# A change to a kernel

A Trainium2 kernel in Tile for eight cores. Each change is traced through the code before it is run; then its result is given, and at the end why.

## The reference

~~~python
import numpy as np
import jax
import jax.numpy as jnp
def _softmax(x, axis=-1):
    return jax.nn.softmax(x, axis=axis)
def _gelu(x):
    return jax.nn.gelu(x, approximate=True)
def _silu(x):
    return jax.nn.silu(x)
def _sigmoid(x):
    return jax.nn.sigmoid(x)
def _layernorm(x, axis=-1, eps=1e-05):
    m = jnp.mean(x, axis=axis, keepdims=True)
    v = jnp.var(x, axis=axis, keepdims=True)
    return (x - m) / jnp.sqrt(v + eps)
def _scatter_add(tgt, idx, src, axis=0):
    return tgt.at[idx].add(src)
def _segment_sum(src, seg, n):
    return jax.ops.segment_sum(src, seg, n)
kernel_name = 'mk_rec_standalone_d1_rec_r8_f1486a'
def setup_float32(seed: int=0):
    np.random.seed(seed)
    _w = jnp.asarray
    def _rec_inputs():
        import jax
        import jax.numpy as jnp
        _rk = jax.random.key(0)
        r_feature = -0.0002422 + 0.999987 * jax.random.normal(jax.random.fold_in(_rk, 1), (2048, 200, 64), jnp.float32)
        return r_feature
    r_feature = _rec_inputs()
    def _L0_rec_setup():
        import jax, jax.numpy as jnp
        import numpy as np
        B, F, E = (256, 200, 64)
        key = jax.random.key(0)
        k1, k2 = jax.random.split(key)
        feature = jax.random.normal(k1, (B, F, E), dtype=jnp.float32)
        weight = 0.01 * jax.random.normal(k2, (F, E, E), dtype=jnp.float32)
        return {'feature': feature, 'weight': weight}
    _L0_rec_all = _L0_rec_setup()
    _L0_rec_in = {k: v for k, v in _L0_rec_all.items() if k in ('weight',)}
    del _L0_rec_all
    return {'r_feature': r_feature, 'L0_rec_weight': _L0_rec_in['weight']}
def reference_float32(r_feature, L0_rec_weight):
    import jax
    import jax.numpy as jnp
    def _L0_rec_ref(feature, weight):
        import jax, jax.numpy as jnp
        import numpy as np
        B, F, E = (256, 200, 64)
        bilinear = jnp.einsum('bie,ied->bid', feature, weight)
        out = jnp.einsum('bid,bjd->bij', bilinear, feature)
        return out
    y = _L0_rec_ref(r_feature, L0_rec_weight)
    return y
_drawn_inputs = setup_float32
def setup_float32(seed=0):
    import zlib
    import numpy as np
    out = dict(_drawn_inputs(seed))
    spreads = {}
    factors = {}
    for name, (base, spread) in spreads.items():
        noise = np.random.default_rng([zlib.crc32(name.encode()), seed]).standard_normal(out[name].shape)
        drawn = base * np.exp(spread * noise) if base else spread * noise
        out[name] = jnp.asarray(drawn.astype(out[name].dtype))
    for name, factor in factors.items():
        out[name] = (out[name] * factor).astype(out[name].dtype)
    return out
def setup_inputs():
    return {k: jnp.asarray(v).astype(jnp.bfloat16) for k, v in setup_float32(0).items()}
def reference(**inputs):
    out = reference_float32(**{k: v.astype(jnp.float32) for k, v in inputs.items()})
    return jax.tree.map(lambda v: v.astype(jnp.bfloat16), out)
~~~

## The kernel

This version passes the check below.

~~~python
import concourse.bass as bass
from concourse import mybir
from concourse.libnrt import (
    PhysicalAddress,
    get_dma_mask_from_physical,
    logical_to_physical_core_id,
)
BF16 = mybir.dt.bfloat16
F32 = mybir.dt.float32
B, F, E = 2048, 200, 64
NM = F // 2
NS = 7
PB = 4
C0 = 8
NQ, QB = 4, 2
C1 = 24
B0 = 8 * C0
BASE = 8 * (C0 + C1)
R0, R1 = C0 // PB, (C0 + C1) // PB
NR = R1 + (B - BASE) // (NS * PB)
C = 32
NPART = 4
PM = NM // NPART
D = 4
NENG = 8
NF = 3
NT = 2
NO = 6
CREDIT_INC = 2
def input_shard_spec():
    return {}
def low_bits(mask, n):
    out = 0
    for b in range(16):
        if mask >> b & 1 and n:
            out |= 1 << b
            n -= 1
    assert n == 0
    return out
def t_groups(c):
    n = max(2, -(-25 // (1024 // (4 * c))))
    return [(25 * x // n, 25 * (x + 1) // n) for x in range(n)]
def row_chunks(c):
    n = -(-NM // (512 // c))
    return [(NM * x // n, NM * (x + 1) // n) for x in range(n)]
def kernel(tc, ins, outs):
    nc = tc.nc
    f, w, out = ins["r_feature"], ins["L0_rec_weight"], outs[0]
    sp, pe, act, dve, gps = nc.sync, nc.tensor, nc.scalar, nc.vector, nc.gpsimd
    engs = [(act, act.copy), (dve, dve.tensor_copy)]
    with tc.sbuf_pool(name="sb", bufs=1) as pool, tc.psum_pool(name="ps", bufs=1) as pp:
        recv = [pool.tile([NM, NS, PB * 2 * F], BF16, name=f"recv{i}") for i in range(D)]
        ident = pool.tile([128, 128], BF16, name="ident")
        warm = pool.tile([1, 8], BF16, name="warm")
        w2 = [pool.tile([128, PM, 128], BF16, name=f"w2_{i}") for i in range(NPART)]
        fb = [pool.tile([128, 25, 128], BF16, name=f"fb{i}") for i in range(NF)]
        tb = [pool.tile([128, 32, NM], BF16, name=f"tb{i}") for i in range(NT)]
        gb = [pool.tile([128, 2, 32, NM], BF16, name=f"gb{i}") for i in range(NT)]
        gq = [pool.tile([128, 2, C0, 32], BF16, name=f"gq{i}") for i in range(2)]
        ob = [pool.tile([NM, PB * 2 * F], BF16, name=f"ob{i}") for i in range(NO)]
        oq = [pool.tile([128, QB * 2 * F], BF16, name=f"oq{i}") for i in range(NPART)]
        tp = [pp.tile([128, 1024], BF16, name=f"tp{i}") for i in range(2)]
        gp = [pp.tile([128, 512], F32, name=f"gp{i}") for i in range(2)]
        op = [pp.tile([128, 2, 512], F32, name=f"op{i}") for i in range(2)]
        sent = [tc.alloc_semaphore(f"sent{i}") for i in range(NO)]
        sentq = tc.alloc_semaphore("sentq")
        def w_load(part, h, eng=sp):
            src = w[:, :, :].rearrange("(m h) e d -> h e m d", h=2)
            return eng.dma_start(
                out=w2[part][64 * h : 64 * h + 64, :, 0:64], in_=src[h, :, part * PM : (part + 1) * PM, :]
            )
        def w_dup(part):
            return dve.tensor_copy(out=w2[part][:, :, 64:128], in_=w2[part][:, :, 0:64])
        def mm_T(s, c, n, x0, x1):
            for x in range(x0, x1):
                last = pe.transpose(
                    tp[n % 2][:, (x - x0) * 4 * c : (x - x0 + 1) * 4 * c], fb[s % NF][0 : 4 * c, x, :], ident[0 : 4 * c, 0 : 4 * c]
                )
            return last
        def ev_T(s, c, n, x0, x1):
            dst = tb[s % NT][:, 0:c, :].rearrange("p b (g x) -> p (b g) x", g=4)[:, :, x0:x1]
            src = tp[n % 2][:, 0 : (x1 - x0) * 4 * c].rearrange("p (x c) -> p c x", c=4 * c)
            return engs[n % 2][1](out=dst, in_=src)
        def mm_G(s, c, m0, m1, h):
            for m in range(m0, m1):
                last = pe.matmul(
                    gp[h][:, (m - m0) * c : (m - m0 + 1) * c],
                    lhsT=w2[m // PM][64 * h : 64 * h + 64, m % PM, :],
                    rhs=tb[s % NT][64 * h : 64 * h + 64, 0:c, m],
                    start=True, stop=True,
                )
            return last
        def ev_G(c, m0, m1, h, dst):
            src = gp[h][:, 0 : (m1 - m0) * c].rearrange("p (m b) -> p b m", b=c)
            return engs[h][1](out=dst, in_=src)
        def mm_O(s, z):
            for x in range(2):
                b = 2 * z + x
                for h in range(2):
                    for j in range(2):
                        last = pe.matmul(
                            op[z % 2][0:NM, j, x * F + h * NM : x * F + (h + 1) * NM],
                            lhsT=gb[s % NT][64 * j : 64 * j + 64, h, b, :],
                            rhs=tb[s % NT][64 * j : 64 * j + 64, b, :],
                            start=True, stop=True,
                        )
            return last
        def mm_Q(part):
            for x in range(QB):
                for h in range(2):
                    for j in range(2):
                        for k in range(NQ):
                            last = pe.matmul(
                                op[part % 2][32 * k : 32 * k + 32, j, x * F + h * NM : x * F + (h + 1) * NM],
                                lhsT=gq[part % 2][64 * j : 64 * j + 64, h, QB * k + x, :],
                                rhs=tb[0][64 * j : 64 * j + 64, QB * k + x, :],
                                start=True, stop=True,
                            )
            return last
        def ev_Q(part, j):
            dst = oq[part][:, :].rearrange("p (q j) -> p j q", j=2)[:, j, :]
            return engs[j][1](out=dst, in_=op[part % 2][:, j, 0 : QB * F])
        def ev_O(v, z, n):
            zz = z % 2
            dst = ob[v % NO][0:n, 4 * F * zz : 4 * F * (zz + 1)].rearrange("p (q j) -> p j q", j=2)
            return engs[zz][1](out=dst, in_=op[zz][0:n, :, 0 : 2 * F])
        def arms():
            for arm in gps.switch_core_id(n=128):
                rank = arm.logical % 8
                if rank == 0:
                    continue
                home = logical_to_physical_core_id(arm.logical - rank, arm.node_id_4)
                to = PhysicalAddress.from_phys(home, node_id=arm.node_id_4)
                mask = low_bits(get_dma_mask_from_physical(int(arm) % 128, home), NENG)
                def send(to_ap, from_ap, sem, local):
                    gps.remote_dma(
                        to_ap, from_ap, remote_sem=sem, local_sem=local,
                        pid=to.pnc, routing_id=to.rid, dma_engine_mask=mask,
                    )
                gps.remote_dma_hostgen_rebase()
                yield rank, send
        def piece(rank, send, u, arr, credit):
            v = u - R0
            if u >= D:
                gps.wait_ge(credit[u % D], CREDIT_INC * (u // D))
            send(recv[u % D][:, rank - 1, :], ob[v % NO][0:NM, :], arr[u % D], sent[v % NO])
        one_fld = [tc.alloc_semaphore(f"fa{i}") for i in range(2)]
        wld = [tc.alloc_semaphore(f"wld{i}") for i in range(NPART)]
        wdup = tc.alloc_semaphore("wdup")
        inig = tc.alloc_semaphore("inig")
        iniv = tc.alloc_semaphore("iniv")
        pT1 = tc.alloc_semaphore("pT1")
        eT1 = [tc.alloc_semaphore("eT1a"), tc.alloc_semaphore("eT1v")]
        pG1 = [tc.alloc_semaphore("pG10"), tc.alloc_semaphore("pG11")]
        eG1 = [tc.alloc_semaphore("eG1a"), tc.alloc_semaphore("eG1v")]
        pO1 = tc.alloc_semaphore("pO1")
        doq = [tc.alloc_semaphore(f"doq{i}") for i in range(NPART)]
        dob = [tc.alloc_semaphore(f"dob{i}") for i in range(NO)]
        none = tc.alloc_semaphore("none")
        fin1 = tc.alloc_semaphore("fin1")
        assert R1 - R0 == NO
        def first_steps(arr0, arr, credit):
            gps.sem_inc(none, 1)
            w_load(0, 0, act).then_inc(wld[0], 16)
            dve.memset(warm[:], 0.0).then_inc(iniv, 1)
            act.wait_ge(iniv, 1)
            act.copy(out=warm[:], in_=warm[:])
            pid = nc.partition_id()
            def load(s, lo, hi, c):
                sp.dma_start(
                    out=fb[s][0 : 4 * c, :, :],
                    in_=f[lo:hi, :, :].rearrange("(u r b) (g x) e -> u r b g (x e)", r=8, b=PB, g=4)[
                        :, bass.ds(pid, 1), :, :, :
                    ],
                ).then_inc(one_fld[s], 16)
            load(0, 0, B0, C0)
            w_load(0, 1).then_inc(wld[0], 16)
            for part in range(1, NPART):
                for h in range(2):
                    w_load(part, h).then_inc(wld[part], 16)
            sp.wait_ge(doq[0], 2)
            load(1, B0, BASE, C1)
            gps.memset(ident[:], 0.0).then_inc(inig, 1)
            gps.wait_ge(inig, 1)
            gps.affine_select(
                out=ident[:], in_=ident[:], compare_op=mybir.AluOpType.not_equal, fill=1.0,
                base=0, pattern=[[-1, 128]], channel_multiplier=1,
            ).then_inc(inig, 1)
            for one in gq:
                dve.memset(one[:], 0.0).then_inc(iniv, 1)
            t0, t1 = t_groups(C0), t_groups(C1)
            n0, n1 = len(t0), len(t0) + len(t1)
            pe.wait_ge(inig, 2)
            n = 0
            for s, c, groups in ((0, C0, t0), (1, C1, t1)):
                pe.wait_ge(one_fld[s], 16)
                for x0, x1 in groups:
                    if n >= 2:
                        pe.wait_ge(eT1[n % 2], n // 2)
                    mm_T(s, c, n, x0, x1).then_inc(pT1, 1)
                    n += 1
                for x in range(2):
                    pe.wait_ge(eT1[x], (n + 1 - x) // 2)
                if s == 0:
                    for part in range(NPART):
                        pe.wait_ge(wdup, part + 1)
                        for h in range(2):
                            if part:
                                pe.wait_ge(eG1[h], part)
                            mm_G(0, C0, part * PM, (part + 1) * PM, h).then_inc(pG1[h], 1)
                        for h in range(2):
                            pe.wait_ge(eG1[h], part + 1)
                        if part >= 2:
                            pe.wait_ge(doq[part - 2], 2)
                        mm_Q(part).then_inc(pO1, 1)
            g = NPART
            for m0, m1 in row_chunks(C1):
                for h in range(2):
                    pe.wait_ge(eG1[h], g)
                    mm_G(1, C1, m0, m1, h).then_inc(pG1[h], 1)
                g += 1
            for h in range(2):
                pe.wait_ge(eG1[h], g)
            for part in (NPART - 2, NPART - 1):
                pe.wait_ge(doq[part], 2)
            for z in range(C1 // 2):
                if z >= 2 and z % 2 == 0:
                    pe.wait_ge(dob[z // 2 - 1], 2)
                mm_O(1, z).then_inc(pO1, 1)
            pe.wait_ge(dob[NO - 1], 2)
            pe.sem_inc(fin1, 1)
            def do_T(s, c, groups, n):
                for x0, x1 in groups:
                    eng = engs[n % 2][0]
                    eng.wait_ge(pT1, n + 1)
                    ev_T(s, c, n, x0, x1).then_inc(eT1[n % 2], 1)
                    n += 1
            def dup(part):
                if part < NPART:
                    dve.wait_ge(wld[part], 32)
                    w_dup(part).then_inc(wdup, 1)
            do_T(0, C0, t0, 0)
            act.wait_ge(iniv, 3)
            dve.wait_ge(iniv, 3)
            dup(0)
            for part in range(NPART):
                for h in range(2):
                    engs[h][0].wait_ge(pG1[h], part + 1)
                    ev_G(C0, part * PM, (part + 1) * PM, h, gq[part % 2][:, h, :, 0:PM]).then_inc(eG1[h], 1)
                dup(part + 1)
                for x in range(2):
                    engs[x][0].wait_ge(pO1, part + 1)
                    ev_Q(part, x).then_inc(doq[part], 1)
            do_T(1, C1, t1, n0)
            g = NPART
            for m0, m1 in row_chunks(C1):
                g += 1
                for h in range(2):
                    engs[h][0].wait_ge(pG1[h], g)
                    ev_G(C1, m0, m1, h, gb[1][:, h, 0:C1, m0:m1]).then_inc(eG1[h], 1)
            for z in range(C1 // 2):
                eng = engs[z % 2][0]
                eng.wait_ge(pO1, NPART + z + 1)
                ev_O(z // 2, z, NM).then_inc(dob[z // 2], 1)
            for rank, send in arms():
                for part in range(NPART):
                    gps.wait_ge(doq[part], 2)
                    for k in range(NQ):
                        u, half = k // R0, k % R0
                        send(
                            recv[u][part * PM : (part + 1) * PM, rank - 1, 2 * F * QB * half : 2 * F * QB * (half + 1)],
                            oq[part][32 * k : 32 * k + PM, :],
                            arr0[part][u] if part < NPART - 1 else arr[u], sentq,
                        )
                for u in range(R0, R1):
                    gps.wait_ge(dob[u - R0], 2)
                    piece(rank, send, u, arr, credit)
                gps.wait_ge(sentq, NPART * NQ * NENG)
                for x in range(NO):
                    gps.wait_ge(sent[x], NENG)
            return pid
        first_done = {(none, 1): recv}
        for i in range(NPART):
            first_done[doq[i], 2] = [oq[i]]
        for i in range(NO):
            first_done[dob[i], 2] = [ob[i]]
        first_done[fin1, 1] = [ident, warm, *w2, *fb[0:2], *tb, gb[1], *gq, *tp, *gp, *op]
        fld = [tc.alloc_semaphore(f"fld{i}") for i in range(NF)]
        pT = tc.alloc_semaphore("pT")
        eT = [tc.alloc_semaphore("eTa"), tc.alloc_semaphore("eTv")]
        pG = [tc.alloc_semaphore("pG0"), tc.alloc_semaphore("pG1")]
        eG = [tc.alloc_semaphore("eGa"), tc.alloc_semaphore("eGv")]
        pO = tc.alloc_semaphore("pO")
        eO = [tc.alloc_semaphore("eOa"), tc.alloc_semaphore("eOv")]
        fin = tc.alloc_semaphore("fin")
        last_step = 2 + (NR - R1) * PB // C
        steps = range(2, last_step)
        nt, ng, no = len(t_groups(C)), len(row_chunks(C)), C // 2
        def senders(pid, arr, credit):
            fr = f[BASE:B, :, :].rearrange("(u q b) (g r) e -> u q b g (r e)", q=NS, b=PB, g=4)
            q = nc.s_assert_within(pid - 1, 0, NS - 1, skip_runtime_bounds_check_because="only cores 1 to 7 run this branch")
            sp.wait_ge(sentq, NPART * NQ * NENG)
            for s in steps:
                i = s - 2
                if i >= NF:
                    sp.wait_ge(pT, nt * (i - NF + 1))
                sp.dma_start(
                    out=fb[s % NF][:, :, :],
                    in_=fr[i * C // PB : (i + 1) * C // PB, bass.ds(q, 1), :, :, :],
                ).then_inc(fld[s % NF], 16)
            def wait_T(eng, n):
                for x in range(2):
                    if (n + 1 - x) // 2:
                        eng.wait_ge(eT[x], (n + 1 - x) // 2)
            for s in steps:
                i = s - 2
                pe.wait_ge(fld[s % NF], 16 * (i // NF + 1))
                for y, (x0, x1) in enumerate(t_groups(C)):
                    n = nt * i + y
                    if n >= 2:
                        pe.wait_ge(eT[n % 2], n // 2)
                    mm_T(s, C, n, x0, x1).then_inc(pT, 1)
                wait_T(pe, nt * (i + 1))
                for x, (m0, m1) in enumerate(row_chunks(C)):
                    for h in range(2):
                        if ng * i + x:
                            pe.wait_ge(eG[h], ng * i + x)
                        mm_G(s, C, m0, m1, h).then_inc(pG[h], 1)
                for h in range(2):
                    pe.wait_ge(eG[h], ng * (i + 1))
                for z in range(no):
                    n = no * i + z
                    if n >= 2:
                        pe.wait_ge(eO[z % 2], n // 2)
                    mm_O(s, z).then_inc(pO, 1)
            for s in steps:
                i = s - 2
                for y, (x0, x1) in enumerate(t_groups(C)):
                    n = nt * i + y
                    eng = engs[n % 2][0]
                    eng.wait_ge(pT, n + 1)
                    if y < 2 and i >= NT:
                        eng.wait_ge(pO, no * (i - NT + 1))
                    ev_T(s, C, n, x0, x1).then_inc(eT[n % 2], 1)
                for x, (m0, m1) in enumerate(row_chunks(C)):
                    for h in range(2):
                        eng = engs[h][0]
                        eng.wait_ge(pG[h], ng * i + x + 1)
                        if x == 0 and i >= NT:
                            eng.wait_ge(pO, no * (i - NT + 1))
                        ev_G(C, m0, m1, h, gb[s % NT][:, h, :, m0:m1]).then_inc(eG[h], 1)
                for z in range(no):
                    v = R1 - R0 + (no * i + z) // 2
                    eng = engs[z % 2][0]
                    eng.wait_ge(pO, no * i + z + 1)
                    eng.wait_ge(sent[v % NO], NENG * (v // NO))
                    ev_O(v, z, NM).then_inc(eO[z % 2], 1)
            for rank, send in arms():
                for u in range(R1, NR):
                    for e in eO:
                        gps.wait_ge(e, u - R1 + 1)
                    piece(rank, send, u, arr, credit)
                for x in range(NO):
                    gps.wait_ge(sent[x], NENG * len(range(x, NR - R0, NO)))
            gps.sem_inc(fin, 1)
        later_done = {(fin, 1): [ident, *recv, *w2, *fb, *tb, *gb, *ob, *tp, *gp, *op]}
        def gather(cc, s0, s1, cred):
            rows = out[:, :, :].rearrange("b (m h) j -> m b (h j)", h=2)
            inc = NS * NENG
            def own_part(part):
                for k in range(NQ):
                    b0 = k // R0 * 8 * PB + k % R0 * QB
                    sp.dma_start(
                        out=rows[part * PM : (part + 1) * PM, b0 : b0 + QB, :],
                        in_=oq[part][32 * k : 32 * k + PM, :].rearrange("p (b q) -> p b q", b=QB),
                    )
            def first_round(part, u):
                ms = slice(part * PM, (part + 1) * PM)
                sem = s0[part][u] if part < NPART - 1 else s1[u]
                cc.wait_inc(sem, (NQ // R0) * inc, acquire=[recv[u][ms, :, :]])
                b0 = u * 8 * PB + PB
                sp.dma_start(
                    out=rows[ms, b0 : b0 + NS * PB, :],
                    in_=recv[u][ms, :, :].rearrange("p q (b x) -> p (q b) x", b=PB),
                )
            def own_piece(u):
                b0 = u * 8 * PB
                sp.dma_start(
                    out=rows[:, b0 : b0 + PB, :],
                    in_=ob[u - R0][0:NM, :].rearrange("p (b q) -> p b q", b=PB),
                )
            def later_round(u):
                slot = recv[u % D]
                cc.wait_inc(s1[u % D], inc, acquire=[slot[:, :, :]])
                b0 = u * 8 * PB + PB if u < R1 else BASE + (u - R1) * NS * PB
                for lo, hi in ((0, 96), (96, NM)):
                    sp.dma_start(
                        out=rows[lo:hi, b0 : b0 + NS * PB, :],
                        in_=slot[lo:hi, :, :].rearrange("p s (b q) -> p (s b) q", b=PB),
                    )
            def give(u):
                if u + D < NR:
                    x = gps.remote_sem_update_broadcast(cred[u % D].sem, release=[recv[u % D][:]])
                    assert x.ins.remote_sem_inc() == 8 * CREDIT_INC
            for part in range(NPART):
                own_part(part)
                for u in range(R0):
                    first_round(part, u)
                    if part == NPART - 1:
                        give(u)
            for u in range(R0, NR):
                if u < R1:
                    own_piece(u)
                later_round(u)
                give(u)
            for i in range(D):
                cc.wait_inc(cred[i], CREDIT_INC * len(range(i, NR - D, D)), block_collective=True)
        with tc.collective(
            replica_groups=[list(range(8))], shared_outs=[r[:] for r in recv], sems=2 * D + (NPART - 1) * R0
        ) as cc:
            s1, cred = cc.sems[0:D], cc.sems[-D:]
            s0 = [[cc.sems[D + p * R0 + u] for u in range(R0)] for p in range(NPART - 1)]
            r0, r1, rc = [[x.sem for x in y] for y in s0], [x.sem for x in s1], [x.sem for x in cred]
            cc.wait_entry_barrier(synchronizes=[])
            with tc.tile_critical(name="first", done=first_done):
                pid = first_steps(r0, r1, rc)
            with tc.If(pid == 0) as cond:
                with tc.manual_schedule(engines={mybir.EngineType.SP, mybir.EngineType.Pool}):
                    gather(cc, s0, s1, cred)
            with cond.Else():
                with tc.tile_critical(name="later", done=later_done):
                    senders(pid, r1, rc)
~~~

## The check

Each version is built for the chip and then run in the instruction-level simulator with its race detector on. The run must end, and the outputs must be finite and agree with the reference within bounds. A version can fail by a data race, a semaphore race, a deadlock, NaN or inf, wrong values, a read of memory that it has not written, or a refusal by the build. The simulator fills memory that was never written with NaN and refuses most reads of bytes that still belong to an earlier tile. Tile gives a tile its slot at its first write; tiles of one tag take their slots in the order in which the code first writes them, while other ready work may be reordered; a deadlock over slots is found when the kernel is built.

## Change 1, to the kernel above

~~~diff
--- before.py
+++ after.py
@@ -17,15 +17,17 @@
 B0 = 8 * C0
 BASE = 8 * (C0 + C1)
 R0, R1 = C0 // PB, (C0 + C1) // PB
+RQ = 2 * R0
 NR = R1 + (B - BASE) // (NS * PB)
 C = 32
 NPART = 4
 PM = NM // NPART
+PARTS = [(0, x * 25, x * 25 + 25) for x in range(4)] + [(1, x * 20, x * 20 + 20) for x in range(5)]
 D = 4
 NENG = 8
 NF = 3
 NT = 2
-NO = 6
+NO = 5
 CREDIT_INC = 2
 def input_shard_spec():
     return {}
@@ -56,9 +58,8 @@
         fb = [pool.tile([128, 25, 128], BF16, name=f"fb{i}") for i in range(NF)]
         tb = [pool.tile([128, 32, NM], BF16, name=f"tb{i}") for i in range(NT)]
         gb = [pool.tile([128, 2, 32, NM], BF16, name=f"gb{i}") for i in range(NT)]
-        gq = [pool.tile([128, 2, C0, 32], BF16, name=f"gq{i}") for i in range(2)]
         ob = [pool.tile([NM, PB * 2 * F], BF16, name=f"ob{i}") for i in range(NO)]
-        oq = [pool.tile([128, QB * 2 * F], BF16, name=f"oq{i}") for i in range(NPART)]
+        oq = [pool.tile([128, QB * 2 * F], BF16, name=f"oq{i}") for i in range(len(PARTS))]
         tp = [pp.tile([128, 1024], BF16, name=f"tp{i}") for i in range(2)]
         gp = [pp.tile([128, 512], F32, name=f"gp{i}") for i in range(2)]
         op = [pp.tile([128, 2, 512], F32, name=f"op{i}") for i in range(2)]
@@ -105,21 +106,23 @@
                             start=True, stop=True,
                         )
             return last
-        def mm_Q(part):
-            for x in range(QB):
+        def mm_Q(i):
+            s, m0, m1 = PARTS[i]
+            for y in range(QB):
                 for h in range(2):
                     for j in range(2):
                         for k in range(NQ):
+                            b = QB * k + y
                             last = pe.matmul(
-                                op[part % 2][32 * k : 32 * k + 32, j, x * F + h * NM : x * F + (h + 1) * NM],
-                                lhsT=gq[part % 2][64 * j : 64 * j + 64, h, QB * k + x, :],
-                                rhs=tb[0][64 * j : 64 * j + 64, QB * k + x, :],
+                                op[i % 2][32 * k : 32 * k + m1 - m0, j, y * F + h * NM : y * F + (h + 1) * NM],
+                                lhsT=gb[s][64 * j : 64 * j + 64, h, b, m0:m1],
+                                rhs=tb[s][64 * j : 64 * j + 64, b, :],
                                 start=True, stop=True,
                             )
             return last
-        def ev_Q(part, j):
-            dst = oq[part][:, :].rearrange("p (q j) -> p j q", j=2)[:, j, :]
-            return engs[j][1](out=dst, in_=op[part % 2][:, j, 0 : QB * F])
+        def ev_Q(i, j):
+            dst = oq[i][:, :].rearrange("p (q j) -> p j q", j=2)[:, j, :]
+            return engs[j][1](out=dst, in_=op[i % 2][:, j, 0 : QB * F])
         def ev_O(v, z, n):
             zz = z % 2
             dst = ob[v % NO][0:n, 4 * F * zz : 4 * F * (zz + 1)].rearrange("p (q j) -> p j q", j=2)
@@ -140,7 +143,7 @@
                 gps.remote_dma_hostgen_rebase()
                 yield rank, send
         def piece(rank, send, u, arr, credit):
-            v = u - R0
+            v = u - RQ
             if u >= D:
                 gps.wait_ge(credit[u % D], CREDIT_INC * (u // D))
             send(recv[u % D][:, rank - 1, :], ob[v % NO][0:NM, :], arr[u % D], sent[v % NO])
@@ -154,12 +157,12 @@
         pG1 = [tc.alloc_semaphore("pG10"), tc.alloc_semaphore("pG11")]
         eG1 = [tc.alloc_semaphore("eG1a"), tc.alloc_semaphore("eG1v")]
         pO1 = tc.alloc_semaphore("pO1")
-        doq = [tc.alloc_semaphore(f"doq{i}") for i in range(NPART)]
-        dob = [tc.alloc_semaphore(f"dob{i}") for i in range(NO)]
+        doq = [tc.alloc_semaphore(f"doq{i}") for i in range(len(PARTS))]
+        dob = [tc.alloc_semaphore(f"dob{i}") for i in range(R1 - RQ)]
         none = tc.alloc_semaphore("none")
         fin1 = tc.alloc_semaphore("fin1")
-        assert R1 - R0 == NO
-        def first_steps(arr0, arr, credit):
+        assert R1 - RQ <= NO and RQ <= D
+        def first_steps(arrq, arr, credit):
             gps.sem_inc(none, 1)
             w_load(0, 0, act).then_inc(wld[0], 16)
             dve.memset(warm[:], 0.0).then_inc(iniv, 1)
@@ -173,118 +176,132 @@
                         :, bass.ds(pid, 1), :, :, :
                     ],
                 ).then_inc(one_fld[s], 16)
+            def w_both(part, hs):
+                for h in hs:
+                    w_load(part, h).then_inc(wld[part], 16)
             load(0, 0, B0, C0)
-            w_load(0, 1).then_inc(wld[0], 16)
-            for part in range(1, NPART):
-                for h in range(2):
-                    w_load(part, h).then_inc(wld[part], 16)
+            w_both(0, [1])
+            w_both(1, [0, 1])
+            load(1, B0, BASE, C1)
+            w_both(2, [0])
             sp.wait_ge(doq[0], 2)
-            load(1, B0, BASE, C1)
+            w_both(2, [1])
+            w_both(3, [0, 1])
             gps.memset(ident[:], 0.0).then_inc(inig, 1)
             gps.wait_ge(inig, 1)
             gps.affine_select(
                 out=ident[:], in_=ident[:], compare_op=mybir.AluOpType.not_equal, fill=1.0,
                 base=0, pattern=[[-1, 128]], channel_multiplier=1,
             ).then_inc(inig, 1)
-            for one in gq:
-                dve.memset(one[:], 0.0).then_inc(iniv, 1)
-            t0, t1 = t_groups(C0), t_groups(C1)
-            n0, n1 = len(t0), len(t0) + len(t1)
+            for one in op:
+                dve.memset(one[:, :, 0 : 2 * F], 0.0).then_inc(iniv, 1)
+            work = []
+            counts = dict(T=0, G=0, Q=0)
+            def add(kind, *what):
+                work.append((kind, counts[kind], what))
+                counts[kind] += 1
+            def add_T(s, c):
+                for x0, x1 in t_groups(c):
+                    add("T", s, c, x0, x1)
+                work.append(("E", counts["T"], ()))
+            def add_Q(i):
+                s, m0, m1 = PARTS[i]
+                add("G", s, (C0, C1)[s], m0, m1)
+                add("Q", i)
+            add_T(0, C0)
+            add_Q(0)
+            add_Q(1)
+            add_T(1, C1)
+            for i in range(2, len(PARTS)):
+                add_Q(i)
+            nq, z0 = len(PARTS), C0 // 2
+            dups = 0
             pe.wait_ge(inig, 2)
-            n = 0
-            for s, c, groups in ((0, C0, t0), (1, C1, t1)):
-                pe.wait_ge(one_fld[s], 16)
-                for x0, x1 in groups:
+            fresh = set()
+            for kind, n, what in work:
+                if kind == "T":
+                    s, c, x0, x1 = what
+                    if s not in fresh:
+                        fresh.add(s)
+                        pe.wait_ge(one_fld[s], 16)
                     if n >= 2:
                         pe.wait_ge(eT1[n % 2], n // 2)
                     mm_T(s, c, n, x0, x1).then_inc(pT1, 1)
-                    n += 1
-                for x in range(2):
-                    pe.wait_ge(eT1[x], (n + 1 - x) // 2)
-                if s == 0:
-                    for part in range(NPART):
-                        pe.wait_ge(wdup, part + 1)
-                        for h in range(2):
-                            if part:
-                                pe.wait_ge(eG1[h], part)
-                            mm_G(0, C0, part * PM, (part + 1) * PM, h).then_inc(pG1[h], 1)
-                        for h in range(2):
-                            pe.wait_ge(eG1[h], part + 1)
-                        if part >= 2:
-                            pe.wait_ge(doq[part - 2], 2)
-                        mm_Q(part).then_inc(pO1, 1)
-            g = NPART
-            for m0, m1 in row_chunks(C1):
-                for h in range(2):
-                    pe.wait_ge(eG1[h], g)
-                    mm_G(1, C1, m0, m1, h).then_inc(pG1[h], 1)
-                g += 1
-            for h in range(2):
-                pe.wait_ge(eG1[h], g)
-            for part in (NPART - 2, NPART - 1):
-                pe.wait_ge(doq[part], 2)
-            for z in range(C1 // 2):
-                if z >= 2 and z % 2 == 0:
-                    pe.wait_ge(dob[z // 2 - 1], 2)
+                if kind == "E":
+                    for x in range(2):
+                        pe.wait_ge(eT1[x], (n + 1 - x) // 2)
+                if kind == "G":
+                    s, c, m0, m1 = what
+                    if s == 0:
+                        pe.wait_ge(wdup, m1 // PM)
+                    for h in range(2):
+                        if n:
+                            pe.wait_ge(eG1[h], n)
+                        mm_G(s, c, m0, m1, h).then_inc(pG1[h], 1)
+                if kind == "Q":
+                    (i,) = what
+                    if i == 0:
+                        pe.wait_ge(iniv, 3)
+                    for h in range(2):
+                        pe.wait_ge(eG1[h], i + 1)
+                    if i >= 2:
+                        pe.wait_ge(doq[i - 2], 2)
+                    mm_Q(i).then_inc(pO1, 1)
+            for i in (nq - 2, nq - 1):
+                pe.wait_ge(doq[i], 2)
+            for z in range(z0, C1 // 2):
+                if z >= z0 + 2 and z % 2 == 0:
+                    pe.wait_ge(dob[(z - z0) // 2 - 1], 2)
                 mm_O(1, z).then_inc(pO1, 1)
-            pe.wait_ge(dob[NO - 1], 2)
+            pe.wait_ge(dob[-1], 2)
             pe.sem_inc(fin1, 1)
-            def do_T(s, c, groups, n):
-                for x0, x1 in groups:
+            def dup(part):
+                dve.wait_ge(wld[part], 32)
+                w_dup(part).then_inc(wdup, 1)
+            for kind, n, what in work:
+                if kind == "T":
+                    s, c, x0, x1 = what
                     eng = engs[n % 2][0]
                     eng.wait_ge(pT1, n + 1)
                     ev_T(s, c, n, x0, x1).then_inc(eT1[n % 2], 1)
-                    n += 1
-            def dup(part):
-                if part < NPART:
-                    dve.wait_ge(wld[part], 32)
-                    w_dup(part).then_inc(wdup, 1)
-            do_T(0, C0, t0, 0)
-            act.wait_ge(iniv, 3)
-            dve.wait_ge(iniv, 3)
-            dup(0)
-            for part in range(NPART):
-                for h in range(2):
-                    engs[h][0].wait_ge(pG1[h], part + 1)
-                    ev_G(C0, part * PM, (part + 1) * PM, h, gq[part % 2][:, h, :, 0:PM]).then_inc(eG1[h], 1)
-                dup(part + 1)
-                for x in range(2):
-                    engs[x][0].wait_ge(pO1, part + 1)
-                    ev_Q(part, x).then_inc(doq[part], 1)
-            do_T(1, C1, t1, n0)
-            g = NPART
-            for m0, m1 in row_chunks(C1):
-                g += 1
-                for h in range(2):
-                    engs[h][0].wait_ge(pG1[h], g)
-                    ev_G(C1, m0, m1, h, gb[1][:, h, 0:C1, m0:m1]).then_inc(eG1[h], 1)
-            for z in range(C1 // 2):
+                if kind == "E" and dups == 0:
+                    dup(0)
+                    dups = 1
+                if kind == "G":
+                    s, c, m0, m1 = what
+                    for h in range(2):
+                        engs[h][0].wait_ge(pG1[h], n + 1)
+                        ev_G(c, m0, m1, h, gb[s][:, h, 0:c, m0:m1]).then_inc(eG1[h], 1)
+                if kind == "Q":
+                    (i,) = what
+                    if i + 1 < NPART:
+                        dup(i + 1)
+                    for j in range(2):
+                        engs[j][0].wait_ge(pO1, i + 1)
+                        ev_Q(i, j).then_inc(doq[i], 1)
+            for z in range(z0, C1 // 2):
                 eng = engs[z % 2][0]
-                eng.wait_ge(pO1, NPART + z + 1)
-                ev_O(z // 2, z, NM).then_inc(dob[z // 2], 1)
+                eng.wait_ge(pO1, nq + z - z0 + 1)
+                ev_O((z - z0) // 2, z, NM).then_inc(dob[(z - z0) // 2], 1)
             for rank, send in arms():
-                for part in range(NPART):
-                    gps.wait_ge(doq[part], 2)
+                for i, (s, m0, m1) in enumerate(PARTS):
+                    gps.wait_ge(doq[i], 2)
                     for k in range(NQ):
-                        u, half = k // R0, k % R0
+                        u, half = s * R0 + k // R0, k % R0
                         send(
-                            recv[u][part * PM : (part + 1) * PM, rank - 1, 2 * F * QB * half : 2 * F * QB * (half + 1)],
-                            oq[part][32 * k : 32 * k + PM, :],
-                            arr0[part][u] if part < NPART - 1 else arr[u], sentq,
+                            recv[u][m0:m1, rank - 1, 2 * F * QB * half : 2 * F * QB * (half + 1)],
+                            oq[i][32 * k : 32 * k + m1 - m0, :],
+                            arrq[i][k // R0], sentq,
                         )
-                for u in range(R0, R1):
-                    gps.wait_ge(dob[u - R0], 2)
+                for u in range(RQ, R1):
+                    gps.wait_ge(dob[u - RQ], 2)
                     piece(rank, send, u, arr, credit)
-                gps.wait_ge(sentq, NPART * NQ * NENG)
-                for x in range(NO):
+                gps.wait_ge(sentq, len(PARTS) * NQ * NENG)
+                for x in range(R1 - RQ):
                     gps.wait_ge(sent[x], NENG)
             return pid
-        first_done = {(none, 1): recv}
-        for i in range(NPART):
-            first_done[doq[i], 2] = [oq[i]]
-        for i in range(NO):
-            first_done[dob[i], 2] = [ob[i]]
-        first_done[fin1, 1] = [ident, warm, *w2, *fb[0:2], *tb, gb[1], *gq, *tp, *gp, *op]
+        first_done = {(none, 1): [ident, warm, *recv, *w2, *fb[0:2], *tb, *gb, *ob[0 : R1 - RQ], *tp, *gp, *op]}
+        first_done |= {(x, 2): [oq[i]] for i, x in enumerate(doq)}
         fld = [tc.alloc_semaphore(f"fld{i}") for i in range(NF)]
         pT = tc.alloc_semaphore("pT")
         eT = [tc.alloc_semaphore("eTa"), tc.alloc_semaphore("eTv")]
@@ -299,11 +316,15 @@
         def senders(pid, arr, credit):
             fr = f[BASE:B, :, :].rearrange("(u q b) (g r) e -> u q b g (r e)", q=NS, b=PB, g=4)
             q = nc.s_assert_within(pid - 1, 0, NS - 1, skip_runtime_bounds_check_because="only cores 1 to 7 run this branch")
-            sp.wait_ge(sentq, NPART * NQ * NENG)
+            for eng in (pe, act, dve):
+                eng.wait_ge(fin1, 1)
+            sp.wait_ge(sentq, len(PARTS) * NQ * NENG)
             for s in steps:
                 i = s - 2
-                if i >= NF:
-                    sp.wait_ge(pT, nt * (i - NF + 1))
+                if i == 1:
+                    sp.wait_ge(sent[R1 - RQ - 1], NENG)
+                if i >= 2:
+                    sp.wait_ge(pT, nt * (i - 1))
                 sp.dma_start(
                     out=fb[s % NF][:, :, :],
                     in_=fr[i * C // PB : (i + 1) * C // PB, bass.ds(q, 1), :, :, :],
@@ -350,10 +371,11 @@
                             eng.wait_ge(pO, no * (i - NT + 1))
                         ev_G(C, m0, m1, h, gb[s % NT][:, h, :, m0:m1]).then_inc(eG[h], 1)
                 for z in range(no):
-                    v = R1 - R0 + (no * i + z) // 2
+                    v = R1 - RQ + (no * i + z) // 2
                     eng = engs[z % 2][0]
                     eng.wait_ge(pO, no * i + z + 1)
-                    eng.wait_ge(sent[v % NO], NENG * (v // NO))
+                    if v >= NO:
+                        eng.wait_ge(sent[v % NO], NENG * (v // NO))
                     ev_O(v, z, NM).then_inc(eO[z % 2], 1)
             for rank, send in arms():
                 for u in range(R1, NR):
@@ -361,38 +383,46 @@
                         gps.wait_ge(e, u - R1 + 1)
                     piece(rank, send, u, arr, credit)
                 for x in range(NO):
-                    gps.wait_ge(sent[x], NENG * len(range(x, NR - R0, NO)))
+                    gps.wait_ge(sent[x], NENG * len(range(x, NR - RQ, NO)))
             gps.sem_inc(fin, 1)
         later_done = {(fin, 1): [ident, *recv, *w2, *fb, *tb, *gb, *ob, *tp, *gp, *op]}
-        def gather(cc, s0, s1, cred):
+        own = [tc.alloc_semaphore(f"own{i}") for i in range(R1 - RQ)]
+        def own_pieces():
+            for v, done in enumerate(dob):
+                act.wait_ge(done, 2)
+                act.copy(out=warm[0:1, v : v + 1], in_=ob[v][0:1, 0:1]).then_inc(own[v], 1)
+        def gather(cc, sq, s1, cred):
             rows = out[:, :, :].rearrange("b (m h) j -> m b (h j)", h=2)
             inc = NS * NENG
-            def own_part(part):
+            def own_part(i):
+                s, m0, m1 = PARTS[i]
                 for k in range(NQ):
-                    b0 = k // R0 * 8 * PB + k % R0 * QB
+                    b0 = s * B0 + k // R0 * 8 * PB + k % R0 * QB
                     sp.dma_start(
-                        out=rows[part * PM : (part + 1) * PM, b0 : b0 + QB, :],
-                        in_=oq[part][32 * k : 32 * k + PM, :].rearrange("p (b q) -> p b q", b=QB),
+                        out=rows[m0:m1, b0 : b0 + QB, :],
+                        in_=oq[i][32 * k : 32 * k + m1 - m0, :].rearrange("p (b q) -> p b q", b=QB),
                     )
-            def first_round(part, u):
-                ms = slice(part * PM, (part + 1) * PM)
-                sem = s0[part][u] if part < NPART - 1 else s1[u]
-                cc.wait_inc(sem, (NQ // R0) * inc, acquire=[recv[u][ms, :, :]])
+            def part_round(i, x):
+                s, m0, m1 = PARTS[i]
+                u = s * R0 + x
+                cc.wait_inc(sq[i][x], (NQ // R0) * inc, acquire=[recv[u][m0:m1, :, :]])
                 b0 = u * 8 * PB + PB
                 sp.dma_start(
-                    out=rows[ms, b0 : b0 + NS * PB, :],
-                    in_=recv[u][ms, :, :].rearrange("p q (b x) -> p (q b) x", b=PB),
+                    out=rows[m0:m1, b0 : b0 + NS * PB, :],
+                    in_=recv[u][m0:m1, :, :].rearrange("p q (b x) -> p (q b) x", b=PB),
                 )
             def own_piece(u):
                 b0 = u * 8 * PB
                 sp.dma_start(
                     out=rows[:, b0 : b0 + PB, :],
-                    in_=ob[u - R0][0:NM, :].rearrange("p (b q) -> p b q", b=PB),
+                    in_=ob[u - RQ][0:NM, :].rearrange("p (b q) -> p b q", b=PB),
                 )
+            def base(u):
+                return u * 8 * PB + PB if u < R1 else BASE + (u - R1) * NS * PB
             def later_round(u):
                 slot = recv[u % D]
                 cc.wait_inc(s1[u % D], inc, acquire=[slot[:, :, :]])
-                b0 = u * 8 * PB + PB if u < R1 else BASE + (u - R1) * NS * PB
+                b0 = base(u)
                 for lo, hi in ((0, 96), (96, NM)):
                     sp.dma_start(
                         out=rows[lo:hi, b0 : b0 + NS * PB, :],
@@ -402,31 +432,37 @@
                 if u + D < NR:
                     x = gps.remote_sem_update_broadcast(cred[u % D].sem, release=[recv[u % D][:]])
                     assert x.ins.remote_sem_inc() == 8 * CREDIT_INC
-            for part in range(NPART):
-                own_part(part)
-                for u in range(R0):
-                    first_round(part, u)
-                    if part == NPART - 1:
-                        give(u)
-            for u in range(R0, NR):
+            for i, (s, m0, m1) in enumerate(PARTS):
+                own_part(i)
+                for x in range(R0):
+                    part_round(i, x)
+                    if m1 == NM:
+                        give(s * R0 + x)
+            for u in range(RQ, NR):
                 if u < R1:
                     own_piece(u)
                 later_round(u)
                 give(u)
             for i in range(D):
                 cc.wait_inc(cred[i], CREDIT_INC * len(range(i, NR - D, D)), block_collective=True)
+        n_sq = R0 * sum(m1 < NM for _, _, m1 in PARTS)
         with tc.collective(
-            replica_groups=[list(range(8))], shared_outs=[r[:] for r in recv], sems=2 * D + (NPART - 1) * R0
+            replica_groups=[list(range(8))], shared_outs=[r[:] for r in recv], sems=2 * D + n_sq
         ) as cc:
-            s1, cred = cc.sems[0:D], cc.sems[-D:]
-            s0 = [[cc.sems[D + p * R0 + u] for u in range(R0)] for p in range(NPART - 1)]
-            r0, r1, rc = [[x.sem for x in y] for y in s0], [x.sem for x in s1], [x.sem for x in cred]
+            s1, cred = cc.sems[0:D], cc.sems[D : 2 * D]
+            rest = iter(cc.sems[2 * D :])
+            sq = [[s1[s * R0 + x] if m1 == NM else next(rest) for x in range(R0)] for s, m0, m1 in PARTS]
+            rq, r1, rc = [[x.sem for x in y] for y in sq], [x.sem for x in s1], [x.sem for x in cred]
             cc.wait_entry_barrier(synchronizes=[])
             with tc.tile_critical(name="first", done=first_done):
-                pid = first_steps(r0, r1, rc)
+                pid = first_steps(rq, r1, rc)
             with tc.If(pid == 0) as cond:
+                with tc.tile_critical(
+                    name="own", done={(x, 1): [ob[v]] + [warm] * (v == R1 - RQ - 1) for v, x in enumerate(own)}
+                ):
+                    own_pieces()
                 with tc.manual_schedule(engines={mybir.EngineType.SP, mybir.EngineType.Pool}):
-                    gather(cc, s0, s1, cred)
+                    gather(cc, sq, s1, cred)
             with cond.Else():
                 with tc.tile_critical(name="later", done=later_done):
                     senders(pid, r1, rc)
~~~

### Trace

1. The hunks in order.
- Constants: RQ = 4, PARTS = 9 tuples (4×25 rows with s=0, 5×20 rows with s=1), NO 6→5. R0=2, R1=8, D=4, NR=72.
- Pools: gq dropped, oq 4→9 tiles.
- mm_Q/ev_Q: indexed by part, lhsT from gb[s], M of 25 or 20.
- piece: v = u − 4. doq has 9 entries, dob 4.
- first_steps: load order, op memsets, a `work` list, mm_O only for z 4..11, sends to recv[0..3] through arrq.
- first_done: nearly all tiles under (none, 1), oq under doq.
- senders: explicit fin1 waits, new fb waits, v offset 4, guard `if v >= NO`.
- gather: parts for u=0..3, new `own` semaphores and a critical on ACT, n_sq collective semaphores beside the 2*D.

2. Space. Per partition: recv 4×22400 = 89600, w2 25600, fb 19200, tb 12800, gb 25600, ob 5×3200 = 16000, oq 9×1600 = 14400, ident and warm about 300. The total is about 203500 B against about 208 KiB = 212992 B, so it fits with 9 KB over. PSUM is unchanged: 1+1+1+1+2+2 = 8 banks.

3. Part geometry. G with s=0 writes 25·8 = 200 fp32 columns; with s=1 it writes 20·24 = 480, under 512. `w2[m // PM]` serves rows that cross a 25-row piece, as 20..39 does. G for s=1 has no wdup wait, but `work` is T0, T1, E, Q0, Q1, T2..T4, E, Q2, Q3, Q4..Q8, and Q3's G waited for wdup ≥ 4 on the same PE stream.

4. Are the unwritten rows of op read? mm_Q writes partitions 32k..32k+24 (or +19), while ev_Q reads all 128. `dve.memset(one[:, :, 0 : 2 * F], 0.0)` fills 400 columns of both banks, exactly the span ev_Q reads. PE does `pe.wait_ge(iniv, 3)` before Q0: warm's 1 plus two memsets, all on DVE, so 3 means both are done. ACT and DVE read op only after pO1, which follows. Rows 20..24 in later parts hold older finite sums; they reach oq, but `32 * k + m1 - m0` stops every send and DMA short of them.

5. PSUM legality of the new matmuls. Start partitions 0/32/64/96 are column tiles, and j=0 and j=1 are different row tiles but select different banks of op. The Trainium skill's PSUM page lets a `first_mm` clear bits, not data; each output region here gets a single matmul, so no partial sum is lost. Operands remain bf16 SBUF to fp32 PSUM.

6. Counters, first trips. T0/T1 evacuate on ACT/DVE; E waits eT1 at 1 and 1. G0 → eG1 1; Q0 waits eG1 ≥ 1. G1 waits eG1 ≥ 1 for gp. T2 waits eT1[0] ≥ 1, T4 waits eT1[0] ≥ 2, and the second E wants 3 and 2. Q2 waits doq[0] ≥ 2 for op[0]. Last: Q8 waits eG1 ≥ 9 and doq[6]. Then doq[7] and doq[8] are waited before mm_O at z=4. z=6 waits dob[0], 8 dob[1], 10 dob[2]; evacuations wait pO1 ≥ 9+z−4+1. The counts agree.

7. Does the split load of w2[2] block itself? SP issues w2[2] half 0, waits doq[0] ≥ 2, then issues half 1. DVE before ev_Q(0) runs dup(1), which needs wld[1] = 32; both halves were issued earlier. dup(2) belongs to Q1, after doq[0]. There is no cycle. Two DMAs share wld[part], but the wait is for the full 32, which only both can give.

8. Sends. Each part gives each x two sends of 8 increments from 7 cores: 112 = `(NQ // R0) * inc`. The last parts use s1[0..1] (i=3) and s1[2..3] (i=8); the other 14 semaphores come from `rest`, and n_sq = 2·(3+4) = 14. give(0), give(1) follow part 3, give(2), give(3) part 8. Piece u=4 waits credit[0] ≥ 2, so a 56 on s1[0] cannot mix with the 112. sentq reaches 9·4·8 = 288, and that is the value waited for.

9. senders against first. With (none, 1) the builder no longer waits for the earlier work. PE, ACT and DVE wait fin1; PE raises it after dob[3] ≥ 2, which the last ACT and DVE evacuations give. PE's own matmuls precede them. So tb, gb, tp, gp, op are free.
SP: fb[2] is fresh. i=1 writes fb[0] after sent[3] ≥ 8, which follows dob[3] and every transpose. i=2 writes fb[1] after pT ≥ nt, behind fin1. i=3 writes fb[2] after pT ≥ 2nt, where nt sufficed. i=7 behaves the same.

10. ob slots. i=0: v=4 is ob[4], unused before. v=5 is ob[0], waiting sent[0] ≥ 8 from v=0. v=9 is ob[4], waiting sent[4] ≥ 8. v=67 is ob[2], waiting 8·13. The final counts use range(x, 68, 5), matching 68 pieces. GpSimd's wait in first covers sent[0..3] only, the four used.

11. Output addresses. Core 0's part with s=1, k=3 goes to 64+32+2 = 98, two batches; u=3 owns 96..99. part_round u=3 writes 100..127. own_piece u=4 reads ob[0] into 128..131. All of the first 256 batches are covered once.

12. Core 0 reading ob. ob is under (none, 1) now, so nothing from first orders SP's `in_=ob[u - RQ]`. The replacement is ACT: `act.wait_ge(done, 2)`, then a copy from ob[v] raising own[v], and `done={(x, 1): [ob[v]] ...}`. Does SP then wait own[v]? The critical only reads ob[v], and a read after a read is not a hazard by itself. The done entry names ob[v] as complete only at own[v] = 1, the form by which oq gets its wait on doq. Whether a read-only tile in that list yields a wait for a later reader is not printed. If it does not, SP would race the evacuation.

13. Other edges of that critical. warm is [1,8], columns 0..3 written; earlier warm writes are ACT's own or ordered by iniv, and dob includes later ACT completions. own[3] needs dob[3] on core 0, which does not need gather, so no cycle arises even if SP waits early.

14. Weighing. Counts, banks, addresses and slot reuse close. The riskiest new access is SP's read of ob[v] on core 0, closed by the done entry `(x, 1): [ob[v]]` if it acts as a wait, as its form suggests; a data race is the remaining alternative. The forecast is a pass.

Verdict before the run: it passes the check (chance of passing: 70 in 100).

### Result

The version failed with a data race.

~~~text
concourse.bass_interp.WorkerRaceCondition: Worker process crashed during simulation: 1 (exit code 1)
Worker 1 raised bass_rust.RaceCondition: Single-core race (core 0)
READ(ob0_117) without proper synchronization with prior op WRITE(ob0_117) which is Activation instruction #24, but this READ is only synchronized with Activation instructions through #23. The current op is SDMA packets on HWDGE queue of SP (qSPDynamicHW) engines 0,1,2,3,4,5,6,7,8,9 (#63 on engine 0).
Prior Instruction I-1128 : ACT TensorCopy wait:S[pO1]>=10 out=[dt.bfloat16@ob0_117_set:[[1600, 100], [1, 2], [2, 400]]] in=[dt.float32@op0_135_set:[[1024, 100], [512, 2], [1, 400]]]  update:S[dob0]++1 layer=timed_kernel
Current Instruction I-8432 :  SP DMACopy wait:S[DMAHW6_88]>=96 out=[dt.bfloat16@out_set+5120000:[[400, 100], [40000, 4], [1, 400]]] in=[dt.bfloat16@ob0_117_set:[[1600, 100], [400, 4], [1, 400]]] queue=qSPDynamicHW mode=Copy oob_is_err=True cce_op=AluOpType.bypass single_packet=False ant_dge_precooked=True  update:S[DMAHW6_88]+=16 layer=timed_kernel
Prior Instruction Traceback:
File "kernel.py", line 458, in kernel
pid = first_steps(rq, r1, rc)
File "kernel.py", line 285, in first_steps
ev_O((z - z0) // 2, z, NM).then_inc(dob[(z - z0) // 2], 1)
File "kernel.py", line 129, in ev_O
return engs[zz][1](out=dst, in_=op[zz][0:n, :, 0 : 2 * F])
Current Instruction Traceback:
File "kernel.py", line 465, in kernel
gather(cc, sq, s1, cred)
File "kernel.py", line 443, in gather
own_piece(u)
File "kernel.py", line 416, in own_piece
sp.dma_start(
E
~~~

## Trying a fix

Step 12 left this alternative open. SP's `own_piece` read of `ob0_117` carries no order on ACT #24, which waits for `pO1` at 10 and raises `dob0`; `own` only reads `ob[v]`. The critical must write `ob[v]`, making SP's read wait for `own[v]` without delaying the other cores.

~~~diff
--- before.py
+++ after.py
@@ -391,5 +391,5 @@
             for v, done in enumerate(dob):
                 act.wait_ge(done, 2)
-                act.copy(out=warm[0:1, v : v + 1], in_=ob[v][0:1, 0:1]).then_inc(own[v], 1)
+                act.copy(out=ob[v][0:1, 0:1], in_=ob[v][0:1, 0:1]).then_inc(own[v], 1)
         def gather(cc, sq, s1, cred):
             rows = out[:, :, :].rearrange("b (m h) j -> m b (h j)", h=2)
@@ -459,5 +459,5 @@
             with tc.If(pid == 0) as cond:
                 with tc.tile_critical(
-                    name="own", done={(x, 1): [ob[v]] + [warm] * (v == R1 - RQ - 1) for v, x in enumerate(own)}
+                    name="own", done={(x, 1): [ob[v]] for v, x in enumerate(own)}
                 ):
                     own_pieces()
~~~

Each in-place copy writes an element that SP's later DMA reads, so the DMA needs `own[v]` at 1. ACT copies only after `dob[v]` reaches 2, which orders both halves of the evacuation before SP. The bf16 value is unchanged, no space is added, and all four tiles are covered. The remaining risks are how the write inside the arm is tracked and a race later in `senders` that the first stop hid. Chance of passing: 80 in 100.

The patched version passed the check.

The pass confirms that the race on ob[0] is gone and that the later reads of ob[1] to ob[3] meet no fault in the simulator; the patched version was not run on a chip. The patch cures the fault and gives up no part of the change. The try's "must write" is too strong: restoring the `dob` entries for ob in `first_done` would also give SP's read its wait. That form was not run. Taking `warm` out of the done list was not tested alone.

## Why change 1 failed

The rule is that the data dependencies for which Tile adds a wait between accesses to an SBUF tile such as ob[v] are a read after a write, a write after a read or a write after a write; a done entry only says when such an access ends. Before the change, `first_done[dob[i], 2] = [ob[i]]` gave SP's read the real end of the write. The change listed ob under `(none, 1)`, which `gps.sem_inc(none, 1)` raises at the start of "first".

A chip could be harmed: engines run independently, and the Trainium skill's overview (The Big Picture) calls unsynchronised access a real hazard. SP could store a half-written ob[0] (not run).

The trace in hindsight. Step 12 reached the exact place and then let it go. It said "a read after a read is not a hazard by itself", which is the deciding fact, and then leaned on "the form by which oq gets its wait on doq". That comparison does not hold: oq is written inside "first" by `ev_Q`, so its later DMA is a read after a write, with doq as completion. In "own", ob[v] appears only as an input.

Step 14 turned the open doubt into a closing line, "if it acts as a wait, as its form suggests". The copy's operands and the `(none, 1)` list, both printed, showed that the writes of ob in "first" had been declared done at its start and that "own" added no write.

The other sums hold on recount: 203200 bytes plus small tiles, 14 semaphores from `rest`, sentq 288, the last v = 67 in ob[2].

To carry over. When a change declares a critical's written tiles done early and a later critical is to carry the real wait, check how the later one uses those tiles and what follows it. If it only reads them and they lie in SBUF, a following writer waits for it but a following reader gets no wait from that read; for a reader, letting it write them, as here, gives the wait.
